# A change to a kernel

A Trainium2 kernel in Tile. Each change is traced through the code before it is run; then its result is given, and at the end why.

## The inputs

From the reference program:

~~~python
kernel_name = 'mk_flamingo_gated_d4_seqx_r8_c29ca9'
~~~

The reference program's inputs, by name, type and shape:

~~~text
x: float32 [16, 56, 256]
ctx_512: float32 [16, 1500, 64]
g_xattn: float32 [4]
g_ffn: float32 [4]
L0_xattn_Wq: float32 [256, 256]
L0_xattn_Wkv_expand: float32 [512, 64]
L0_xattn_Wout: float32 [256, 256]
L0_ffn_Wg: float32 [16, 256]
L0_ffn_W1: float32 [16, 176, 256]
L0_ffn_W2: float32 [16, 256, 176]
L0_ffn_W3: float32 [16, 176, 256]
L0_ffn_W1s: float32 [352, 256]
L0_ffn_W2s: float32 [256, 352]
L0_ffn_W3s: float32 [352, 256]
L1_xattn_Wq: float32 [2048, 256]
L1_xattn_w_kc_q: float32 [16, 128, 192]
L1_xattn_w_kc_kv: float32 [16, 128, 64]
L1_xattn_W_qr: float32 [16, 192, 64]
L1_xattn_W_kr: float32 [16, 64, 64]
L1_xattn_Wo: float32 [256, 2048]
L1_ffn_weight: float8_e4m3fn [256, 256]
L1_ffn_weight_scale: float32 []
L1_ffn_input_scale: bfloat16 []
L2_xattn_Wq: float32 [2048, 256]
L2_xattn_w_kc_q: float32 [16, 128, 192]
L2_xattn_w_kc_kv: float32 [16, 128, 64]
L2_xattn_W_qr: float32 [16, 192, 64]
L2_xattn_W_kr: float32 [16, 64, 64]
L2_xattn_Wo: float32 [256, 2048]
L2_ffn_router_w: float32 [256, 8]
L2_ffn_gate_w: float32 [8, 256, 512]
L2_ffn_up_w: float32 [8, 256, 512]
L2_ffn_down_w: float32 [8, 512, 256]
L3_xattn_Wq: float32 [2048, 256]
L3_xattn_w_kc_q: float32 [16, 128, 192]
L3_xattn_w_kc_kv: float32 [16, 128, 64]
L3_xattn_W_qr: float32 [16, 192, 64]
L3_xattn_W_kr: float32 [16, 64, 64]
L3_xattn_Wo: float32 [256, 2048]
L3_ffn_router_w: float32 [16, 256]
L3_ffn_expert_bias: float32 [16]
L3_ffn_gate_proj: float32 [16, 256, 224]
L3_ffn_up_proj: float32 [16, 256, 224]
L3_ffn_down_proj: float32 [16, 224, 256]
~~~

## The kernel

This version passes the check below. Parts that the changes do not touch are left out, as marked.

~~~python
from contextlib import ExitStack, contextmanager
import numpy as np
import concourse.bass as bass
import concourse.tile as tile
from concourse import mybir
from concourse._compat import with_exitstack
from concourse.masks import make_identity
F32 = mybir.dt.float32
BF16 = mybir.dt.bfloat16
I32 = mybir.dt.int32
U8 = mybir.dt.uint8
AF = mybir.ActivationFunctionType
ALU = mybir.AluOpType
AX = mybir.AxisListType
PSUM = bass.MemoryType.PSUM
B, S, D = 16, 56, 256
L, DC = 1500, 64
H = 16
TP = 2 * S
NT = B // 2
KP, KC = 125, 12
# ... lines 22 to 32 stand in the diff
    shape = list(ap.shape)
    shape[axis] = n
    return ap.to_broadcast(shape)
@with_exitstack
def flamingo_kernel(ctx: ExitStack, tc: tile.TileContext, d: dict, out: bass.AP):
    nc = tc.nc
    x_d = d["x"].rearrange("(t p) c -> p t c", p=TP)
    out_d = out.rearrange("(t p) c -> p t c", p=TP)
    const = ctx.enter_context(tc.tile_pool(name="const", bufs=1))
    wpool = ctx.enter_context(tc.tile_pool(name="wpool", bufs=2))
    stat = ctx.enter_context(tc.tile_pool(name="stat", bufs=2))
    psm = ctx.enter_context(tc.tile_pool(name="psm", bufs=2, space=PSUM))
    in_order = tc.keep_in_program_order
    def misc():
        return psm.tile([128, 512], F32, tag="m", name="m_ps")
    lent = [None]
    def room(n):
        return misc()[:, 0:n] if lent[0] is None else lent[0][:, QT : QT + n]
# ... lines 51 to 54 left out
    def load_constants():
        in_order(nc.gpsimd.dma_start(small, d["small"]))
# ... lines 57 to 63 left out
    small = const.tile([128, C_N], F32, name="small")
    xnT = const.tile([128, 2, NT, TP], F32, name="xnT")
    ones = const.tile([128, 128], F32, name="ones")
    nc.vector.memset(ones, 1.0)
    onesb = const.tile([128, 512], BF16, name="onesb")
    nc.vector.memset(onesb, 1.0)
    def occupy(n):
        ps = misc()
        for _ in range(n):
            in_order(nc.tensor.matmul(ps, onesb[:, 0:128], onesb, start=True, stop=True))
    dram = ctx.enter_context(tc.tile_pool(name="dram", bufs=1, space=bass.MemoryType.DRAM))
    rows = dram.tile([16 * CT, 128, DX], F32, name="rows")
    results = dram.tile([B * S, 4, D], F32, name="results")
    turned_kv = dram.tile([NT, 128, L], F32, name="turned_kv")
    def inverse_root(pool, var, n=1):
# ... lines 79 to 81 left out
        in_order(nc.vector.tensor_scalar(v[:, 0], var, EPS, None, ALU.add))
        in_order(nc.vector.tensor_scalar(half, v[:, 0].bitcast(I32), 1, None, ALU.logical_shift_right))
        in_order(nc.vector.tensor_scalar(y.bitcast(I32), half, -1.0, float(0x5F3759DF), ALU.mult, ALU.add))
        in_order(nc.vector.tensor_scalar(v[:, 0], v[:, 0], -0.5, None, ALU.mult))
        yield "X"
        for i in range(3):
# ... lines 88 to 92 left out
            in_order(nc.vector.scalar_tensor_tensor(y, v[:, 1], 1.5, y, ALU.add, ALU.mult))
# ... lines 94 to 98 left out
    def rest_of(root):
        while True:
            try:
                next(root)
            except StopIteration as e:
                return e.value
    class Normed:
# ... lines 106 to 113 left out
        def root(self, t):
            rstd = self.pool.tile([TP, 2], F32, name="nrstd", bufs=4)
            in_order(nc.vector.tensor_scalar(rstd, self.mv[:, :, 1], EPS, None, ALU.add))
            in_order(nc.scalar.activation(rstd, rstd, AF.Sqrt))
            self.kept[t] = self.mv, rstd
        def apply(self, t):
            mv, rstd = self.kept.pop(t)
            self.xn = self.pool.tile([TP, 2, D], F32, name="nxn")
            in_order(nc.vector.reciprocal(rstd, rstd))
            for u in range(2):
                in_order(nc.vector.tensor_scalar(
                    self.xn[:, u, :], x[:, t + u, :], mv[:, u, 0:1], rstd[:, u : u + 1], ALU.subtract, ALU.mult
                ))
        def turn(self, t, o=None):
            ps = misc()[:, 0 : 4 * TP].rearrange("p (k u c) -> p k u c", k=2, u=2)
            for u in range(2):
                for k in range(2):
                    in_order(nc.tensor.transpose(ps[:, k, u, :], self.xn[:, u, k * 128 : (k + 1) * 128], ident[0:TP, 0:TP]))
            in_order(nc.scalar.copy(xnT[:, :, t : t + 2, :] if o is None else o, ps))
    class Next:
# ... lines 134 to 140 left out
        def absorb(self, *gs):
            todo = [absorbing(self.l, g, self.G, self.pool, self.made, in_order) for g in gs]
            while todo:
                todo = [a for a in todo if next(a, self) is not self]
        def tile(self, t):
            n = self.normed
            n.stats(t)
            if t % 2 == 0 and t > 0:
                n.apply(t - 2)
                n.turn(t - 2)
            if t % 2 == 1:
                n.root(t - 1)
            if t == NT - 1:
                n.apply(t - 1)
                n.turn(t - 1)
    def load_heads(name, src, g):
        p, m, *rest = src.shape
        n = m // (H // 2)
        size = n * int(np.prod(rest))
# ... lines 160 to 165 left out
    def load_absorbed(l, g):
        loaded[l, g] = [
            load_heads(n, d[f"L{l}_{n}"], g)
            for n in ("wqr", "wkr", "wkc", "wq", "wkv", "wo")
        ]
    def absorbing(l, g, G, pool, made, pin):
        if (l, g) not in loaded:
            load_absorbed(l, g)
        wqr, wkr, wkc, wq, wkv, wo = loaded.pop((l, g))
        bufs = {1: 4, 2: 5, 3: 4}[l]
        if l == 2:
            M = pool.tile([128, 2, 3 * 128], F32, name="Mr", bufs=bufs)
            for k in range(2):
                ps = misc()[:, 0 : 2 * DQ].rearrange("p (j c) -> p j c", j=2)
# ... lines 180 to 185 left out
            ps = misc()
# ... lines 187 to 192 left out
        else:
            ps = misc()
# ... lines 195 to 202 left out
            ps = misc()
# ... lines 204 to 207 left out
            ps = misc()
# ... lines 209 to 216 left out
        ps = misc()
# ... lines 218 to 221 left out
    def spread(qT, ps, g, half, scalar=False, pin=lambda i: i):
        pv = ps.rearrange("p (t b s) -> p t b s", t=4, b=2)
        for a in range(2):
            qv = qT[:, 4 * half : 4 * half + 4, :].rearrange("p t (a s h) -> p t a h s", a=2, s=S)[:, :, a, g, :]
            for b in range(2):
# ... lines 227 to 233 left out
                copied.append(i)
    def queries(l, qT, G, pp, made):
        with ExitStack() as st:
# ... lines 237 to 252 left out
            def project_roped(g, half, M):
                rs = []
                for c in range(3):
# ... lines 256 to 265 left out
                    nc.gpsimd.tensor_tensor(r, r, o, ALU.add)
                    rs.append(r.rearrange("p n s -> p (n s)"))
# ... lines 268 to 278 left out
            for g, half in [(g, half) for half in range(2) for g in range(n)] + [(g, half) for g in range(n, H // 2) for half in range(2)]:
                if g + 1 >= n and half == (0 if g >= n else 1) and g + 1 < H // 2:
                    for _ in absorbing(l, g + 1, G, pp, made, lambda i: i):
                        pass
# ... lines 283 to 294 left out
        def late():
            if l == 2:
                return
            ps = misc()[:, 0 : 4 * TP]
# ... lines 299 to 304 left out
    def attention_mha(router, roping, sh):
        with ExitStack() as st:
# ... lines 307 to 336 left out
            mask = load("mask", [128, S], d["causal"], nc.gpsimd)
# ... lines 338 to 340 left out
            in_order(nc.gpsimd.tensor_copy(maskb, bcast(mask, 1, 8)))
            in_order(nc.gpsimd.memset(qT[:, :, B * S :], 0.0))
            in_order(nc.gpsimd.memset(kbs[1], 0.0))
            for i in range(2):
                for b in range(2):
                    in_order(nc.gpsimd.tensor_copy(vbs[i][:, b, :, 32:34], bcast(small[0:TP, C_M : C_M + 2], 1, H // 2)))
            router.load_weights()
            wo = load("wo", [128, 2, D], d["L0_wo"], nc.gpsimd)
            clear = clear_rows(ap1)
            for _ in range(6):
                next(clear)
# ... lines 352 to 364 left out
            def keep_keys(t):
                ps = made.pop(("k", t))
# ... lines 367 to 376 left out
            def keep_values(t):
                pv = made.pop(("v", t)).rearrange("p (b g a c) -> p b g a c", b=2, g=H // 2, a=2)
                for a in range(2):
                    in_order(nc.scalar.activation(vbs[t % 2][:, :, :, 16 * a : 16 * a + 16], pv[:, :, :, a, :], AF.Copy, scale=small[0:TP, C_M + a : C_M + a + 1]))
# ... lines 381 to 410 left out
            class Pair:
# ... lines 412 to 433 left out
                def shift(self):
                    self.mx = ap.tile([128, 2, 8], F32, name="mx")
                    self.p = ap.tile([128, 2, 8, S], F32, name="p0")
                    for u in range(2):
                        in_order(nc.vector.tensor_reduce(self.mx[:, u], self.s[u], AX.X, ALU.max))
                        in_order(nc.vector.tensor_tensor(self.p[:, u], self.s[u], bcast(self.mx[:, u], 2, S), ALU.subtract))
                def exps(self):
                    in_order(nc.scalar.activation(self.p, self.p, AF.Exp))
                def turned(self):
                    self.pT = ap.tile([TP, H // 2, 128], F32, name="pT0")
                    self.ps = []
                    for u in range(2):
# ... lines 446 to 448 left out
                        self.ps.append(ps)
# ... lines 450 to 452 left out
                def values(self):
                    self.c = misc()
# ... lines 455 to 465 left out
                def turn_context(self):
                    ps = misc()
# ... lines 468 to 471 left out
                def project(self):
                    self.o = misc()[0:TP, 0:D]
                    for k in range(2):
                        in_order(nc.tensor.matmul(self.o, self.ctxT[:, k].rearrange("p b s -> p (b s)"), wo[:, k, :], start=k == 0, stop=k == 1))
                def add(self):
                    in_order(nc.vector.scalar_tensor_tensor(
                        x[:, self.t, :], self.o, gates[0:TP, 0:1], x[:, self.t, :], ALU.mult, ALU.add
                    ))
            batches = [router.token_tiles(t, 2) for t in range(0, NT, 2)]
            def route(i, *phases):
                for k in phases:
                    if (i - k) % 2 == 0 and 0 <= (i - k) // 2 < len(batches):
                        next(batches[(i - k) // 2])
            pairs = [Pair(t) for t in range(NT)]
            def at(i):
# ... lines 487 to 496 left out
            for i in range(NT + 1):
                new, cur = at(i), at(i - 1)
# ... lines 499 to 526 left out
                if cur:
                    cur.project()
                    cur.add()
# ... lines 530 to 533 left out
                for _ in range(5):
                    next(clear, None)
# ... lines 536 to 546 left out
    def attention_mla(l, nxt, router=None, behind=None, tail=None):
        with ExitStack() as st:
            if router is not None:
                router.load_weights()
            def keys_again(t):
                kvTs[t] = kp.tile([128, L], F32, name="kvT")
# ... lines 553 to 566 left out
            dram_rd = st.enter_context(tc.tile_pool(name=f"a{l}d", bufs=3, space=bass.MemoryType.DRAM))
# ... lines 568 to 575 left out
            def keys(t, z):
# ... lines 577 to 580 left out
                if z == 0:
                    kvTs[t] = kp.tile([128, L], F32, name="kvT")
                ps = misc()
# ... lines 584 to 590 left out
            class Step:
# ... lines 592 to 612 left out
                def exps0(self):
                    self.p = [ap.tile([QT, L], F32, name=f"p{b}") for b in range(2)]
# ... lines 615 to 627 left out
                def invert(self):
# ... lines 629 to 633 left out
                    in_order(nc.gpsimd.tensor_tensor(d[:, 0:1], d[:, 0:1], d[:, 1:2], ALU.add))
                    in_order(nc.gpsimd.tensor_tensor(d[:, 2:3], d[:, 2:3], d[:, 0:1], ALU.add))
# ... lines 636 to 641 left out
                def turned(self, n):
# ... lines 643 to 645 left out
                    ps = sp0[n - 1] if 1 <= n <= 3 else misc()
# ... lines 647 to 658 left out
                def values(self):
                    lent[0] = misc()
# ... lines 661 to 666 left out
                def keep(self):
                    for a in range(2):
                        lo, hi = max(self.j * QT, 448 * a), min((self.j + 1) * QT, 448 * (a + 1))
                        for b in range(2):
                            if lo < hi:
                                cols = slice(lo - self.j * QT, hi - self.j * QT)
                                in_order(nc.vector.tensor_tensor(
                                    ctxs[self.t][64 * a : 64 * a + 64, b, lo - 448 * a : hi - 448 * a],
# ... lines 675 to 678 left out
            def project(t):
                ctxT = ctxs.pop(t)
# ... lines 681 to 684 left out
                in_order(nc.vector.scalar_tensor_tensor(x[:, t, :], ps[0:TP, 0:D], gates[0:TP, l : l + 1], x[:, t, :], ALU.mult, ALU.add))
# ... lines 686 to 692 left out
            def at(i):
# ... lines 694 to 697 left out
            def go(slot):
                nonlocal wanted
                if wanted[0] == slot:
                    wanted = next(after, "none")
            for k in range(n + 2):
                new, turn, val = at(k), at(k - 1), at(k - 2)
                if k == 1:
                    for _ in late:
                        pass
# ... lines 707 to 717 left out
                if k == 0:
                    late = late()
                    next(late, None)
# ... lines 721 to 724 left out
                if val:
                    val.values()
                    val.keep()
                for i in range(6):
# ... lines 729 to 731 left out
                    if turn:
                        turn.turned(i)
                    if i == 1:
                        if pending:
                            for _ in after:
                                pass
                            after, wanted, pending = pending, "Z", None
                        go("Z")
                    if turn:
                        turn.keep_turned(i)
# ... lines 742 to 744 left out
                if tail is not None and k > 0:
                    next(behind, None)
                    next(behind, None)
# ... lines 748 to 750 left out
            for _ in after:
                pass
            after = pending
            if tail is None:
                for _ in after:
                    pass
            else:
                next(after)
                next(after)
            return after
    class Roping:
# ... lines 762 to 770 left out
        def parts(self):
            hd = DC // 2
            for t in range(NT):
# ... lines 774 to 776 left out
                        self.rot[:, :, :, mine], kv[:, t, :, :, other], bcast(self.sin[:, :, mine], 2, 2), ALU.mult
                    ))
                    yield
                for c in (slice(0, KC // 2), slice(KC // 2, KC)):
                    in_order(nc.vector.tensor_tensor(kv[:, t, c], kv[:, t, c], bcast(self.cos[:, c], 2, 2), ALU.mult))
                    yield
                for c in (slice(0, KC // 2), slice(KC // 2, KC)):
                    in_order(nc.vector.tensor_tensor(kv[:, t, c], kv[:, t, c], self.rot[:, c], ALU.add))
                    yield
    class Router:
# ... lines 787 to 793 stand in the diff
                self.bias = keep.tile([TP, self.n_e], F32, name="bias")
            self.total = None
            self.sent = []
        def load_weights(self):
            in_order(nc.gpsimd.dma_start(self.wr, d[f"L{self.l}_wr"]))
            if self.l == 3:
                in_order(nc.gpsimd.dma_start(self.bias, d["L3_bias"].to_broadcast([TP, self.n_e])))
        def token_tile(self, t):
            l, n_e, top, pool = self.l, self.n_e, self.top, self.pool
            st = pool.tile([TP, 6], F32, name="st")
# ... lines 804 to 807 left out
            xr = pool.tile([TP, top, DX], F32, name="xr")
            yield "X"
            in_order(nc.vector.tensor_scalar(xr[:, 0, 0:D], x[:, t, :], mv[:, 0:1], rstd, ALU.subtract, ALU.mult))
            yield "Z"
            c = C_D4 + 4 * t if top == 4 else C_D1 + t
            in_order(nc.gpsimd.tensor_copy(xr[:, :, D : D + 1], small[0:TP, c : c + top].unsqueeze(2)))
# ... lines 814 to 816 left out
            xt = pool.tile([128, 2, TP], F32, name="xt")
            in_order(nc.vector.tensor_copy(xt, ps.rearrange("p (k c) -> p k c", k=2)))
            yield "X"
            for j in range(1, top):
# ... lines 821 to 824 left out
            for k in range(2):
                in_order(nc.tensor.matmul(lg, xt[:, k, :], self.wr[:, k, :], start=k == 0, stop=k == 1))
# ... lines 827 to 830 left out
            else:
                in_order(nc.vector.tensor_tensor(p, lg, self.bias, ALU.add))
# ... lines 833 to 839 left out
            if l == 2:
                in_order(nc.vector.tensor_scalar(p, p, 1.0, None, ALU.add))
# ... lines 842 to 852 left out
            in_order(nc.gpsimd.tensor_tensor(gt, gt, eq, ALU.add))
            yield "X"
            in_order(nc.vector.tensor_reduce(rank, gt, AX.X, ALU.add))
            sel = pool.tile([TP, n_e], F32, name="sel")
            in_order(nc.vector.tensor_scalar(sel, rank, float(top), None, ALU.is_lt))
            total = pool.tile([TP, n_e], F32, name="total", bufs=2)
            if t > 0:
                in_order(nc.vector.tensor_tensor(total, sel, self.total, ALU.add))
            else:
                in_order(nc.vector.tensor_copy(total, sel))
            yield "Z"
            before = room(n_e)[0:TP]
            in_order(nc.tensor.matmul(before, small[0:TP, C_U : C_U + TP], sel, start=True, stop=t == 0))
            if t > 0:
                in_order(nc.tensor.matmul(before, ones[0:TP, 0:TP], self.total, start=False, stop=True))
            self.total = total
            place = pool.tile([TP, n_e], F32, name="place")
            in_order(nc.vector.tensor_tensor(place, before, small[0:TP, C_BASE : C_BASE + n_e], ALU.add))
            yield "E"
            is_j = pool.tile([TP, top, n_e], F32, name="is_j")
            prod = pool.tile([TP, top, n_e], F32, name="prod")
            slot = pool.tile([TP, top], F32, name="slot")
            sloti = pool.tile([TP, top], I32, name="sloti")
            in_order(nc.vector.tensor_tensor(is_j, bcast(rank, 1, top), bcast(small[0:TP, C_J : C_J + top], 2, n_e), ALU.is_equal))
            in_order(nc.vector.tensor_tensor(prod, is_j, bcast(place, 1, top), ALU.mult))
            in_order(nc.vector.tensor_reduce(slot, prod, AX.X, ALU.add))
            in_order(nc.vector.tensor_copy(sloti, slot))
            flat = rows.rearrange("a p c -> (a p) c")
            for j in range(top):
                i = nc.gpsimd.indirect_dma_start(
                    flat[0 : n_e * CT * 128, :], bass.IndirectOffsetOnAxis(ap=sloti[:, j : j + 1], axis=0), xr[:, j, :], None
# ... lines 884 to 886 left out
                self.sent.append(i)
                in_order(i)
            in_order(nc.vector.tensor_tensor(is_j, is_j, bcast(p, 1, top), ALU.mult))
            in_order(nc.vector.tensor_reduce(self.weight[:, t, :], is_j, AX.X, ALU.add))
            yield "end"
        def token_tiles(self, t, n):
            n_e, top, pool = self.n_e, self.top, self.pool
# ... lines 894 to 901 left out
            next(rstd)
            next(rstd)
            yield
            rstd = rest_of(rstd)
            xr = tmp("xr", top, DX, bufs=2)
            for u in range(n):
                in_order(nc.vector.tensor_scalar(
                    xr[:, u, 0, 0:D], x[:, t + u, :], mv[:, u, 0:1], rstd[:, u : u + 1], ALU.subtract, ALU.mult
                ))
            yield
            ps = misc()
            for u in range(n):
# ... lines 914 to 916 left out
                c = C_D4 + 4 * (t + u)
                in_order(nc.gpsimd.tensor_copy(xr[:, u, :, D : D + 1], small[0:TP, c : c + top].unsqueeze(2)))
            in_order(nc.scalar.copy(xnT[:, :, t : t + n, :], ps[:, 0 : 2 * n * TP].rearrange("p (u k c) -> p k u c", u=n, k=2)))
            yield
            lg = misc()[0:TP, 0 : n * n_e].rearrange("p (u e) -> p u e", u=n)
# ... lines 922 to 927 left out
            in_order(nc.vector.tensor_tensor(p, lg, bcast(top_p, 2, n_e), ALU.subtract))
            in_order(nc.scalar.activation(p, p, AF.Exp))
            yield
            in_order(nc.vector.tensor_reduce(sum_p, p, AX.X, ALU.add))
# ... lines 932 to 938 left out
            in_order(nc.vector.tensor_tensor(gt, gt, eq, ALU.add))
            in_order(nc.vector.tensor_reduce(rank, gt, AX.X, ALU.add))
            yield
            for u in range(n):
                in_order(nc.scalar.copy(xr[:, u, 1:top, 0:D], bcast(xr[:, u, 0, 0:D], 1, top - 1)))
            yield
            in_order(nc.vector.tensor_scalar(sel, rank, float(top), None, ALU.is_lt))
            total = tmp("total", n_e, bufs=2)
            so_far = [self.total]
            for u in range(n):
                if so_far[u] is None:
                    in_order(nc.vector.tensor_copy(total[:, u], sel[:, u]))
                else:
                    in_order(nc.vector.tensor_tensor(total[:, u], sel[:, u], so_far[u], ALU.add))
                so_far.append(total[:, u])
            self.total = so_far[n]
            yield
            before = misc()[0:TP, 0 : n * n_e].rearrange("p (u e) -> p u e", u=n)
            for u in range(n):
                in_order(nc.tensor.matmul(before[:, u, :], small[0:TP, C_U : C_U + TP], sel[:, u, :], start=True, stop=so_far[u] is None))
                if so_far[u] is not None:
                    in_order(nc.tensor.matmul(before[:, u, :], ones[0:TP, 0:TP], so_far[u], start=False, stop=True))
            yield
            is_j, prod = tmp("is_j", top, n_e), tmp("prod", top, n_e)
            place, slot = tmp("place", n_e), tmp("slot", top)
            in_order(nc.vector.tensor_tensor(is_j, bcast(rank, 2, top), bcast(bcast(small[0:TP, C_J : C_J + top], 2, n_e), 1, n), ALU.is_equal))
            sloti = pool.tile([TP, 2, top], I32, name="sloti")[:, 0:n]
            in_order(nc.vector.tensor_tensor(place, before, bcast(small[0:TP, C_BASE : C_BASE + n_e], 1, n), ALU.add))
            in_order(nc.vector.tensor_tensor(prod, is_j, bcast(place, 2, top), ALU.mult))
            in_order(nc.vector.tensor_reduce(slot, prod, AX.X, ALU.add))
            in_order(nc.vector.tensor_copy(sloti, slot))
            flat = rows.rearrange("a p c -> (a p) c")
            for u in range(n):
                for j in range(top):
                    i = nc.gpsimd.indirect_dma_start(
                        flat[0 : n_e * CT * 128, :], bass.IndirectOffsetOnAxis(ap=sloti[:, u, j : j + 1], axis=0), xr[:, u, j, :], None
                    )
                    for o in self.sent:
                        tc.declare_no_dep(i.ins, o.ins, reason="different rows: a place is given once")
                    self.sent.append(i)
                    in_order(i)
# ... lines 980 to 995 stand in the diff
            pos = pool.tile([n_c, 1], F32, name="pos")
# ... lines 997 to 1002 stand in the diff
            in_order(nc.tensor.matmul(ps[0:1, 128:129], ones[0:n_c, 0:1], left[:, 1:2], start=True, stop=True))
            self.tab = keep.tile([1, 2, n_t], I32, name="tab")
            in_order(nc.vector.tensor_copy(self.tab, ps[0:1, 0:128].rearrange("p (i n) -> p i n", i=2)[:, :, 0:n_t]))
            self.live = keep.tile([1, 1], I32, name="live")
            in_order(nc.vector.tensor_copy(self.live, ps[0:1, 128:129]))
            ps = misc()
# ... lines 1009 to 1014 stand in the diff
                nc.vector.tensor_reduce(red, self.weight, AX.X, ALU.add)
                nc.vector.reciprocal(red, red)
                nc.vector.tensor_tensor(self.weight, self.weight, bcast(red, 2, self.top), ALU.mult)
            nc.vector.tensor_scalar(self.weight, self.weight, gates[0:TP, 4 + self.l : 5 + self.l], None, ALU.mult)
    def clear_rows(pool):
        zero = pool.tile([128, DX], F32, name="zero")
        in_order(nc.gpsimd.memset(zero, 0.0))
        for e in range(16):
            in_order(nc.sync.dma_start(rows[e * CT : (e + 1) * CT].rearrange("c p x -> p c x"), bcast(zero, 1, CT)))
# ... lines 1024 to 1030 stand in the diff
            right = st.enter_context(ExitStack())
            side = {"side": "right"} if l == 0 else {}
            def pool(name, bufs, **kw):
                stack = right if "side" in kw else st
                return stack.enter_context(tc.tile_pool(name=f"f{l}{name}", bufs=bufs, reuse_waits="tile", **kw))
            pw, pp = pool("w", 4, **side), pool("", 3, **side)
            ps_h = pool("h", 2 if l == 2 else 4, space=PSUM)
            ps_o = pool("o", 2, space=PSUM)
            def load_number(i, c, m):
                return nc.values_load(
                    r.tab[0:1, c, i : i + 1],
                    engines=[mybir.EngineType.SP],
                    min_val=0,
# ... lines 1044 to 1061 stand in the diff
                    in_order(nc.tensor.transpose(ps[:, k * 128 : (k + 1) * 128], xt[:, k * 128 : (k + 1) * 128], ident))
# ... lines 1063 to 1069 stand in the diff
                for k in range(2):
                    for s in range(nb):
                        n = 2 * ff // nb
                        in_order(nc.tensor.matmul(ps[:, s, 0:n], xT[:, k, :], wgu[:, k, s * n : (s + 1) * n], start=k == 0, stop=k == 1))
                gu = ps[:, :, 0 : 2 * ff // nb]
                g, u = (gu[:, 0, :], gu[:, 1, :]) if nb == 2 else (gu[:, 0, 0:ff], gu[:, 0, ff : 2 * ff])
                act = pp.tile([128, ff], F32, name="act")
                in_order(nc.scalar.activation(act, g, AF.Silu))
                in_order(nc.vector.tensor_tensor(act, u, act, ALU.mult))
                return act
            def turn_hidden(h):
                ps = misc()
                for f in range(nf):
                    in_order(nc.tensor.transpose(ps[0:ft, f * 128 : (f + 1) * 128], h[:, f * ft : (f + 1) * ft], ident))
                hT = pp.tile([ft, nf, 128], F32, name="hT")
                in_order(nc.vector.tensor_copy(hT.rearrange("p n c -> p (n c)"), ps[0:ft, 0 : nf * 128]))
# ... lines 1086 to 1088 left out
            def down(hT, wd, to):
                ps = ps_o.tile([128, D], F32, name="y_ps")
                for f in range(nf):
                    in_order(nc.tensor.matmul(ps, hT[:, f, :], wd[:, f, :], start=f == 0, stop=f == nf - 1))
                y = pp.tile([128, D], F32, name="y", bufs=6)
                in_order(nc.scalar.copy(y, ps))
                i = nc.gpsimd.indirect_dma_start(
                    flat, bass.IndirectOffsetOnAxis(ap=to[:, 0:1], axis=0), y, None, bounds_check=B * S * top - 1, oob_is_err=False
                )
                for o in sent:
                    tc.declare_no_dep(i.ins, o.ins, reason="different rows: a token's choice has one place")
                sent.append(i)
                in_order(i)
            between = []
            if l == 0:
# ... lines 1104 to 1107 left out
                next(last)
                next(before)
                next(last)
                next(before)
                now[0][0]()
                next(before)
                for _ in range(4):
                    next(last)
                now[1][0]()
                for _ in range(3):
# ... lines 1118 to 1150 stand in the diff
                if i % 4 == 3 and between:
                    for work in between.pop(0):
                        work()
                every, ahead = (1, n_sure - 4 - i) if l == 0 else (2, n_sure - 3 - i)
                if ahead >= 0 and ahead % every == 0 and ahead // every < len(by_pe):
                    t = by_pe[len(by_pe) - 1 - ahead // every]
# ... lines 1157 to 1172 stand in the diff
            else:
                pd = pool("d", 1)
                r.finish_weights()
# ... lines 1176 to 1187 stand in the diff
            pt = pool("t", NT, **side)
            back = []
            for t in range(NT):
                back.append(pt.tile([TP, top, D], F32, name="back"))
                in_order(nc.sync.dma_start(back[t], flat[t * TP * top : (t + 1) * TP * top].rearrange("(p j) c -> p j c", j=top)))
            occupy({0: 4, 2: 20, 3: 30}[l])
            sums = {}
            def add_up(t):
                if t not in by_pe:
                    return
# ... lines 1198 to 1201 left out
                for j in range(top):
                    in_order(nc.tensor.matmul(ps, diag[t][:, j, :], back[t][:, j, :], start=j == 0, stop=j == top - 1))
# ... lines 1204 to 1206 left out
            for t in range(NT):
# ... lines 1208 to 1210 left out
                if t in by_pe:
                    in_order(nc.vector.tensor_tensor(x[:, t, :], x[:, t, :], sums.pop(t), ALU.add))
                else:
                    for j in range(top):
                        in_order(nc.vector.scalar_tensor_tensor(x[:, t, :], y[:, j, :], r.weight[:, t, j : j + 1], x[:, t, :], ALU.mult, ALU.add))
# ... lines 1216 to 1221 left out
    class Shared:
        def __init__(self, keep):
            self.w = [
                (keep.tile([128, 2, 2, 176], F32, name=f"swgu{e}"), keep.tile([88, 2, D], F32, name=f"swd{e}")) for e in range(2)
            ]
        def load(self):
            for e, (wgu, wd) in enumerate(self.w):
                in_order(nc.sync.dma_start(wgu, d["L0_wgu"][16 + e]))
                in_order(nc.sync.dma_start(wd, d["L0_wd"][16 + e]))
# ... lines 1231 to 1233 left out
        def parts(self, e, half):
            wgu, wd = self.w[e]
            made = {}
            def multiply(f):
# ... lines 1238 to 1240 left out
                for s in range(2):
                    ps = self.ps_h.tile([88, 4 * TP], F32, tag="gu_ps", name="sgu_ps")
                    for k in range(2):
                        in_order(nc.tensor.matmul(
                            ps,
                            wgu[:, k, s, f * 88 : (f + 1) * 88],
# ... lines 1247 to 1250 left out
                    made[f].append(ps)
# ... lines 1252 to 1255 left out
            def down(v):
                ps = self.ps_o.tile([TP, D], F32, tag="y_ps", name="sy_ps")
                for f in range(2):
                    in_order(nc.tensor.matmul(ps, made["hT"][:, f, v * TP : (v + 1) * TP], wd[:, f, :], start=f == 0, stop=f == 1))
                t = 4 * half + v
                in_order(nc.vector.scalar_tensor_tensor(x[:, t, :], ps, gates[0:TP, 4:5], x[:, t, :], ALU.mult, ALU.add))
            def both(v):
                down(v)
                down(v + 1)
            return [[lambda f=f: multiply(f), lambda f=f: activate(f)] for f in range(2)] + [[lambda v=v: both(v)] for v in (0, 2)]
    def fp8_matrix(w8, sc):
        with tc.tile_pool(name="f1d", bufs=1, side="right", reuse_waits="tile") as p1:
# ... lines 1268 to 1280 left out
            in_order(nc.vector.tensor_scalar(bits, mag, 960.0, None, ALU.add))
# ... lines 1282 to 1285 left out
            in_order(nc.vector.tensor_scalar(w8, val, -(2.0**-6), None, ALU.add))
# ... lines 1287 to 1291 left out
            in_order(nc.vector.tensor_tensor(w8, w8, val, ALU.add))
# ... lines 1293 to 1295 left out
            in_order(nc.vector.scalar_tensor_tensor(w8, tmp, 1.0, w8, ALU.add, ALU.mult))
# ... lines 1297 to 1305 left out
    def fp8_tile(t, w8, sc, pool):
# ... lines 1307 to 1312 left out
        def apply(mv, rstd):
            v = pool.tile([TP, D], F32, name="xn")
            in_order(nc.vector.tensor_scalar(v, x[:, t, :], mv[:, 0:1], rstd, ALU.subtract, ALU.mult))
            return v
        def turn(v, o):
            ps = room(2 * TP).rearrange("p (k c) -> p k c", k=2)
            for k in range(2):
                in_order(nc.tensor.transpose(ps[:, k, :], v[:, k * 128 : (k + 1) * 128], ident[0:TP, 0:TP]))
            in_order(nc.vector.tensor_copy(o, ps))
# ... lines 1322 to 1331 left out
        in_order(nc.vector.tensor_tensor(v, v, c, ALU.add))
        in_order(nc.vector.tensor_tensor(v, v, c, ALU.subtract))
        yield "Z"
        x8 = pool.tile([128, 2, TP], F32, name="x8T")
        turn(v, x8)
        yield "Z!"
        ps = room(D)[0:TP]
        for k in range(2):
            in_order(nc.tensor.matmul(ps, x8[:, k, :], w8[:, k, :], start=k == 0, stop=k == 1))
        in_order(nc.vector.scalar_tensor_tensor(x[:, t, :], ps, sc[0:TP, 3:4], x[:, t, :], ALU.mult, ALU.add))
# ... lines 1342 to 1347 left out
        turn(v, xnT[:, :, t, :])
    @contextmanager
    def routed(l):
        with tc.tile_pool(name=f"r{l}c", bufs=1) as keep, ExitStack() as temporary:
            yield Router(l, keep, temporary)
    with tc.tile_pool(name="rope", bufs=1) as rope, routed(0) as r:
# ... lines 1354 to 1357 left out
    with ExitStack() as keep:
        f1w = keep.enter_context(tc.tile_pool(name="f1w", bufs=1, reuse_waits="tile"))
        matrix = f1w.tile([128, 2, D], F32, name="w8"), f1w.tile([128, 4], F32, name="sc")
        parts8 = keep.enter_context(tc.tile_pool(name="f1c", bufs=1, reuse_waits="tile"))
        left = attention_mla(1, nxt, behind=fp8_matrix(*matrix), tail=lambda t: fp8_tile(t, *matrix, parts8))
# ... lines 1363 to 1365 left out
        for slot in left:
# ... lines 1367 to 1369 left out
        for _ in left:
            pass
# ... lines 1372 to 1380 left out
def _rope_tables(n, dim):
    inv = (np.float32(1.0) / np.float32(10000.0) ** (np.arange(0, dim, 2, dtype=np.float32) / np.float32(dim))).astype(np.float32)
    f = np.arange(n, dtype=np.float32)[:, None] * inv[None, :]
    sin, cos = np.repeat(np.sin(f), 2, axis=-1), np.repeat(np.cos(f), 2, axis=-1)
    half = dim // 2
    sin = np.concatenate([-sin[:, :half], sin[:, half:]], axis=-1)
    return sin.astype(np.float32), cos.astype(np.float32)
def _constants():
    sin_k, cos_k = _rope_tables(L, DC)
    sin_q, cos_q = _rope_tables(S, DQ)
    a, b = np.arange(64), np.arange(32)
    chunks = np.stack([np.concatenate([a, a + 96]), np.concatenate([b + 64, b + 64, b + 160, b + 160])])
    i = np.arange(S)
    causal = np.where(i[None, :] <= i[:, None], 0.0, NEG).astype(np.float32)
    e = np.arange(16)
    tri = (e[None, :] < e[:, None]).astype(np.float32)
    small = np.zeros((128, C_N), np.float32)
    p = np.arange(128)
    small[:, C_U : C_U + TP] = p[:, None] < np.arange(TP)[None, :]
    small[:, C_BASE : C_BASE + 16] = np.arange(16) * CT * 128
    small[:, C_J : C_J + 4] = np.arange(4)
    token = np.arange(NT)[None, :] * TP + p[:, None]
# ... lines 1403 to 1412 stand in the diff
        "small": small,
        "sin_k": sin_k.reshape(KP, KC, DC),
        "cos_k": cos_k.reshape(KP, KC, DC),
        "sin_q": sin_q.T[chunks].transpose(1, 0, 2),
        "cos_q": cos_q.T[chunks].transpose(1, 0, 2),
        "causal": np.concatenate([causal, np.zeros((64 - S, S), np.float32)] * 2, axis=0),
        "tri": np.broadcast_to(tri, (TP, 16, 16)),
    }
def _gate_up(gate, up):
    e, _, f = gate.shape
    return np.stack([gate.reshape(e, 2, 128, f), up.reshape(e, 2, 128, f)], axis=3).transpose(0, 2, 1, 3, 4)
def _down(w, ft):
    e, f, _ = w.shape
    return w.reshape(e, f // ft, ft, D).transpose(0, 2, 1, 3)
def _rows(w):
    return w.reshape(2, 128, -1).transpose(1, 0, 2)
def _arrange(i):
    a = {
        "x": i["x"].reshape(B * S, D),
        "ctx": i["ctx_512"].reshape(NT, 2, KP, KC, DC).transpose(0, 2, 3, 1, 4),
        "keys0": i["ctx_512"].reshape(NT, 2, L, DC)[:, :, 0:S].transpose(1, 2, 0, 3),
# ... lines 1434 to 1437 left out
    wide = np.zeros((H, 32, D + DC), np.float32)
# ... lines 1439 to 1444 left out
    for l in (1, 2, 3):
        p = f"L{l}_xattn_"
        a[f"L{l}_wq"] = i[p + "Wq"].reshape(H, 128, D).transpose(1, 0, 2)
        wkc = i[p + "w_kc_q"]
        if l == 2:
            order = np.concatenate([np.arange(0, 64), np.arange(96, 160), np.arange(64, 96), np.arange(160, 192)])
            a[f"L{l}_wkc"] = wkc.transpose(1, 0, 2)[:, :, order]
        else:
            a[f"L{l}_wkc"] = wkc.transpose(2, 0, 1).reshape(2, 96, H, 128).transpose(1, 2, 0, 3)
        wqr = i[p + "W_qr"]
        if l == 2:
            wqr = wqr[:, order, :].reshape(8, 2, DQ, 64).transpose(1, 3, 0, 2)
            both = np.zeros((2, 64, 8, 2, 128), np.float32)
# ... lines 1458 to 1460 left out
            a[f"L{l}_wqr"] = both.reshape(128, 8, 2, 128)
        else:
            a[f"L{l}_wqr"] = wqr.reshape(H, 2, 96, 64).transpose(2, 0, 1, 3)
        blocks = np.zeros((2, 64, 8, 2, 64), np.float32)
        for j in range(2):
            blocks[j, :, :, j, :] = i[p + "W_kr"].reshape(8, 2, 64, 64)[:, j].transpose(2, 0, 1)
        a[f"L{l}_wkr"] = blocks.reshape(128, 8, 128)
        a[f"L{l}_wkv"] = i[p + "w_kc_kv"].transpose(1, 0, 2)
        a[f"L{l}_wo"] = i[p + "Wo"].T.reshape(H, 128, D).transpose(1, 0, 2)
    w1 = np.concatenate([i["L0_ffn_W1"], i["L0_ffn_W1s"].reshape(2, 176, D)]).transpose(0, 2, 1)
    w3 = np.concatenate([i["L0_ffn_W3"], i["L0_ffn_W3s"].reshape(2, 176, D)]).transpose(0, 2, 1)
    w2 = np.concatenate([i["L0_ffn_W2"].transpose(0, 2, 1), i["L0_ffn_W2s"].T.reshape(2, 176, D)])
# ... lines 1473 to 1475 left out
    a["L1_w8"] = np.ascontiguousarray(i["L1_ffn_weight"].T).view(np.uint8)
# ... lines 1477 to 1486 left out
def kernel(**inputs):
    import concourse.bacc as bacc
    from concourse.bass_utils import run_bass_kernel_spmd
    given = {k: np.asarray(v) for k, v in inputs.items()}
    arrays = {k: np.ascontiguousarray(v) for k, v in {**_arrange(given), **_constants()}.items()}
# ... lines 1492 to 1501 left out
~~~

## The check

Each version is built for the chip and then run in the instruction-level simulator with its race detector on. The run must end, and the outputs must be finite and agree with the reference within bounds. A version can fail by a data race, a semaphore race, a deadlock, NaN or inf, wrong values, a read of memory that it has not written, or a refusal by the build. The simulator fills memory that was never written with NaN and refuses most reads of bytes that still belong to an earlier tile. Tile gives a tile its slot at its first write; tiles of one tag take their slots in the order in which the code first writes them, while other ready work may be reordered; a deadlock over slots is found when the kernel is built. The race detector takes semaphore waits and drains, with what follows from them, as order. Queue order serves between TensorE's matmuls and transposes, except in the row-tile case below; on another engine it does not order a compute instruction's write after an earlier compute instruction's read, whatever the distance. It also counts as data races, when nothing orders them, two engines on one PSUM bank and 32-partition quadrant, reads included; two matmuls from different row tiles of one tiling mode into one bank and quadrant; and two Pool instructions in which different Q7 cores both read or both write the same 16 partitions, the cores being counted from each operand's start partition. A wait on an engine's compute instruction covers its earlier compute instructions. Most reads of SBUF or PSUM bytes last written under another tensor's name are refused, padding included.

## Change 1, to the kernel above

~~~diff
--- before.py
+++ after.py
@@ -22,11 +22,11 @@
 DQ = 192
 QT = 128
 EPS = 1e-5
-MOE = {0: (16, 88, 2, 4, 43, 34), 2: (8, 128, 4, 1, 14, 8), 3: (16, 112, 2, 4, 43, 36)}
+MOE = {0: (16, 88, 2, 4, 2, 22, 1), 2: (8, 128, 4, 1, 1, 6, 0), 3: (16, 112, 2, 4, 2, 22, 5)}
 CT = 7
 DX = D + 1
 FAR = 65536.0
-C_U, C_BASE, C_J, C_D4, C_D1, C_ROW, C_C, C_E, C_CAND, C_P, C_M, C_N = 0, 112, 128, 132, 164, 172, 215, 216, 217, 218, 219, 221
+C_U, C_BASE, C_J, C_D4, C_D1, C_ROW, C_C, C_E, C_CAND, C_P, C_M, C_N = 0, 112, 128, 132, 164, 172, 215, 217, 218, 219, 221, 223
 NEG = -1.0e30
 def bcast(ap, axis, n):
     ap = ap.unsqueeze(axis)
@@ -787,7 +787,7 @@
         def __init__(self, l, keep, temporary):
             self.l, self.keep, self.temporary = l, keep, temporary
             self.pool = temporary.enter_context(tc.tile_pool(name=f"r{l}", bufs=1))
-            self.n_e, _, _, self.top, self.n_t, self.n_sure = MOE[l]
+            self.n_e, _, _, self.top, self.fixed, self.n_t, _ = MOE[l]
             self.wr = keep.tile([128, 2, self.n_e], F32, name="wr")
             self.weight = keep.tile([TP, NT, self.top], F32, name="weight")
             if l == 3:
@@ -980,16 +980,26 @@
             in_order(nc.vector.tensor_tensor(is_j, is_j, bcast(p, 2, top), ALU.mult))
             in_order(nc.vector.tensor_reduce(self.weight[:, t : t + n, :], is_j, AX.X, ALU.add))
             yield "end"
+        def fixed_masks(self):
+            n_e = self.n_e
+            ps = misc()[:, 0:n_e]
+            in_order(nc.tensor.matmul(ps, ones[0:TP, :], self.total, start=True, stop=True))
+            self.fixed_mask = self.keep.tile([128, n_e, self.fixed], F32, name="fmask")
+            for c in range(self.fixed):
+                in_order(nc.vector.tensor_scalar(self.fixed_mask[:, :, c], ps, small[:, C_P + c : C_P + c + 1], FAR, ALU.is_le, ALU.mult))
         def table(self):
             n_e, n_t, pool, keep = self.n_e, self.n_t, self.pool, self.keep
             n_c = n_e * CT
+            c_c = C_C + 2 - self.fixed
             rep = pool.tile([TP, n_e, CT], F32, name="rep")
             in_order(nc.vector.tensor_copy(rep, bcast(self.total, 2, CT)))
+            yield
             ps = misc()
             in_order(nc.tensor.matmul(ps[0:n_c, 0:1], rep.rearrange("p e c -> p (e c)"), ones[0:TP, 0:1], start=True, stop=True))
             left = pool.tile([n_c, 2], F32, name="left")
-            in_order(nc.vector.tensor_scalar(left[:, 0:1], ps[0:n_c, 0:1], small[0:n_c, C_C : C_C + 1], None, ALU.subtract))
+            in_order(nc.vector.tensor_scalar(left[:, 0:1], ps[0:n_c, 0:1], small[0:n_c, c_c : c_c + 1], None, ALU.subtract))
             in_order(nc.vector.tensor_scalar(left[:, 1:2], left[:, 0:1], 0.0, None, ALU.is_gt))
+            yield
             ps = misc()
             in_order(nc.tensor.matmul(ps[0:n_c, 0:1], small[0:n_c, C_U : C_U + n_c], left[:, 1:2], start=True, stop=True))
             hot = pool.tile([n_c, 2, n_t], F32, name="hot")
@@ -997,6 +1007,7 @@
             in_order(nc.vector.tensor_copy(pos, ps[0:n_c, 0:1]))
             in_order(nc.vector.tensor_scalar(hot[:, 0, :], small[0:n_c, C_ROW : C_ROW + n_t], pos, left[:, 1:2], ALU.is_equal, ALU.mult))
             in_order(nc.vector.tensor_scalar(hot[:, 1, :], hot[:, 0, :], left[:, 0:1], None, ALU.mult))
+            yield
             ps = misc()
             for i, c in enumerate((C_E, C_CAND)):
                 in_order(nc.tensor.matmul(ps[0:1, i * 64 : i * 64 + n_t], small[0:n_c, c : c + 1], hot[:, 0, :], start=True, stop=True))
@@ -1009,6 +1020,7 @@
             in_order(nc.tensor.matmul(ps[:, 0:n_t], ones[0:n_c, :], hot[:, 1, :], start=True, stop=True))
             self.mask = keep.tile([128, n_t], F32, name="mask")
             in_order(nc.vector.tensor_scalar(self.mask, ps[:, 0:n_t], small[:, C_P : C_P + 1], FAR, ALU.is_le, ALU.mult))
+            yield
         def finish_weights(self):
             if self.l == 3:
                 red = self.pool.tile([TP, NT], F32, name="red")
@@ -1024,7 +1036,9 @@
             yield
     def moe(r, nxt=None, tail=None, rest=None, sh=None):
         l = r.l
-        n_e, ft, nf, top, n_t, n_sure = MOE[l]
+        n_e, ft, nf, top, fixed, n_t, sure = MOE[l]
+        n_fixed = n_e * fixed
+        n_sure = n_fixed + sure
         ff = ft * nf
         nb = -(-2 * ff // 512)
         with ExitStack() as st:
@@ -1044,18 +1058,30 @@
                     max_val=m - 1,
                     skip_runtime_bounds_check_because="a sum over a column with at most one 1, of numbers below the bound",
                 )
+            held = {}
             def load_weights(i):
-                e = load_number(i, 0, n_e)
+                k = i // fixed if i < n_fixed else i
+                if k in held:
+                    return held[k]
+                at = k if i < n_fixed else load_number(i - n_fixed, 0, n_e)
                 wgu = pw.tile([128, 2, 2 * ff], F32, name="wgu")
                 wd = pw.tile([ft, nf, D], F32, name="wd")
-                in_order(nc.sync.dma_start(wgu, d[f"L{l}_wgu"][bass.ds(e, 1)].rearrange("o p k s f -> p (o k) (s f)")))
-                in_order(nc.sync.dma_start(wd, d[f"L{l}_wd"][bass.ds(e, 1)].rearrange("o p n c -> p (o n) c")))
-                return wgu, wd
+                in_order(nc.sync.dma_start(wgu, d[f"L{l}_wgu"][bass.ds(at, 1)].rearrange("o p k s f -> p (o k) (s f)")))
+                in_order(nc.sync.dma_start(wd, d[f"L{l}_wd"][bass.ds(at, 1)].rearrange("o p n c -> p (o n) c")))
+                held[k] = wgu, wd
+                return held[k]
             def load_rows(i):
-                a = load_number(i, 1, n_e * CT)
+                if i < n_fixed:
+                    a = i // fixed * CT + i % fixed
+                else:
+                    a = load_number(i - n_fixed, 1, n_e * CT)
                 xt = pw.tile([128, DX], F32, name="xrow")
                 in_order(nc.sync.dma_start(xt, rows[bass.ds(a, 1)].rearrange("o p c -> (o p) c")))
                 return xt
+            def mask_of(i):
+                if i < n_fixed:
+                    return r.fixed_mask[:, i // fixed, i % fixed : i % fixed + 1]
+                return r.mask[:, i - n_fixed : i - n_fixed + 1]
             def turn(i, xt):
                 ps = misc()
                 for k in range(2):
@@ -1063,7 +1089,7 @@
                 xT = pp.tile([128, 2, 128], F32, name="xT")
                 in_order(nc.scalar.copy(xT.rearrange("p k c -> p (k c)"), ps[:, 0:256]))
                 to = pp.tile([128, 1], I32, name="to", bufs=5)
-                in_order(nc.vector.tensor_scalar(to, xt[:, D : D + 1], r.mask[:, i : i + 1], None, ALU.add))
+                in_order(nc.vector.tensor_scalar(to, xt[:, D : D + 1], mask_of(i), None, ALU.add))
                 return xT, to
             def hidden(xT, wgu):
                 ps = ps_h.tile([128, nb, 512], F32, name="gu_ps")
@@ -1118,33 +1144,44 @@
                     next(last)
                 next(last)
                 next(last)
-                r.table()
+                r.fixed_masks()
+                for _ in r.table():
+                    pass
             else:
-                r.table()
+                for i in range(3):
+                    load_weights(i)
+                r.fixed_masks()
+                table = r.table()
             by_pe = {0: tuple(range(NT)), 2: (), 3: (0, 2, 4, 5, 6)}[l]
             diag = {}
-            def tiles(lo, hi, weights, loads, during=None):
-                for i in range(lo + len(loads), min(lo + 3, hi)):
-                    weights.append(load_weights(i))
-                    loads.append(load_rows(i))
-                xs, hs, hTs = {lo: turn(lo, loads[0])}, {}, {}
+            def tiles(lo, hi, during=None):
+                loads = {}
+                def prefetch(i):
+                    if i < hi and i not in loads:
+                        load_weights(i)
+                        loads[i] = load_rows(i)
+                    if i + 1 < min(hi, n_fixed):
+                        load_weights(i + 1)
+                for i in range(lo, min(lo + 3, hi)):
+                    prefetch(i)
+                xs, hs, hTs = {lo: turn(lo, loads.pop(lo))}, {}, {}
                 for i in range(lo, hi + 2):
-                    if i + 3 < hi:
-                        loads.append(load_rows(i + 3))
-                        weights.append(load_weights(i + 3))
+                    prefetch(i + 3)
                     if i < hi:
-                        hs[i] = hidden(xs[i][0], weights[i - lo][0])
+                        hs[i] = hidden(xs[i][0], load_weights(i)[0])
                     if lo + 1 <= i <= hi:
                         hTs[i - 1] = turn_hidden(hs.pop(i - 1))
                     if i + 1 < hi:
-                        xs[i + 1] = turn(i + 1, loads[i + 1 - lo])
+                        xs[i + 1] = turn(i + 1, loads.pop(i + 1))
                     if i >= lo + 2:
-                        down(hTs.pop(i - 2), weights[i - 2 - lo][1], xs.pop(i - 2)[1])
+                        down(hTs.pop(i - 2), load_weights(i - 2)[1], xs.pop(i - 2)[1])
                     if during:
                         during(i)
             def during(i):
                 if l == 2 and i == 3:
                     load_absorbed(3, 2)
+                if l > 0 and i > 0:
+                    next(table, None)
                 if rest:
                     next(rest, None)
                     next(rest, None)
@@ -1157,16 +1194,15 @@
                     diag[t] = pd.tile([TP, top, TP], F32, name=f"diag{t}")
                     for j in range(top):
                         in_order(nc.gpsimd.tensor_scalar(diag[t][:, j, :], ident[0:TP, 0:TP], r.weight[:, t, j : j + 1], None, ALU.mult))
-            weights, loads = [], []
             if l == 0:
-                weights = [load_weights(i) for i in range(3)]
+                for i in range(4):
+                    load_weights(i)
                 for part in now[0:2]:
                     part[1]()
                 for part in now[2:]:
                     for work in part:
                         work()
                 r.temporary.close()
-                loads = [load_rows(i) for i in range(3)]
                 rest = rest()
                 pd = pool("d", 1)
                 r.finish_weights()
@@ -1176,12 +1212,15 @@
                 occupy(14 if l == 3 else 8)
                 if l == 2:
                     nxt.absorb(0)
-            tiles(0, n_sure, weights, loads, during)
+            tiles(0, n_sure, during)
+            if l > 0:
+                for _ in table:
+                    pass
             for _ in rest or ():
                 pass
             live = nc.values_load(r.live[0:1, 0:1], min_val=0, max_val=n_t, skip_runtime_bounds_check_because="a count of the tiles")
-            with tc.If(live > n_sure):
-                tiles(n_sure, n_t, [], [])
+            with tc.If(live > sure):
+                tiles(n_sure, n_fixed + n_t)
             if nxt:
                 nxt.absorb(*((0, 1) if l == 0 else (1, 2)))
             right.close()
@@ -1403,10 +1442,11 @@
     small[:, C_D4 : C_D4 + 32] = (token[:, :, None] * 4 + np.arange(4)).reshape(128, 32)
     small[:, C_D1 : C_D1 + 8] = token
     small[:, C_ROW : C_ROW + 43] = np.arange(43)
-    small[:, C_C] = p % CT * 128
+    for fixed in (1, 2):
+        small[:, C_C + 2 - fixed] = np.where(p % CT < fixed, 1.0e6, p % CT * 128)
     small[:, C_E] = p // CT
     small[:, C_CAND] = p
-    small[:, C_P] = p
+    small[:, C_P], small[:, C_P + 1] = p, p - 128
     small[:, C_M] = p < S
     small[:, C_M + 1] = (p >= S) & (p < TP)
     return {
~~~

### Trace

1. Inventory.
 - MOE gains `fixed` and `sure`; the C_* columns shift (two C_C, two C_P, C_N 223).
 - Router reads `fixed`; new `fixed_masks` (tag "m" PSUM, `fmask` SBUF); `table` becomes a generator with four added yields and one final one.
 - `moe`: n_fixed = 32, 8, 32; n_sure = 33, 8, 37; `held` dictionary; static or register-held indices for weights and rows; `mask_of`; `tiles` prefetches through `held` and `loads`.
 - Calls: `fixed_masks` and `table` drained for l=0, stepped in `during` for l>0; the If becomes `live > sure`.
 - Constants: two C_C columns; `small[:, C_P], small[:, C_P + 1] = p, p - 128`.

2. Column layout. C_ROW is 172 to 214 (43 columns), C_C 215 to 216, C_E 217, C_CAND 218, C_P 219 to 220, C_M 221 to 222, C_N 223. No overlap. `c_c = C_C + 2 - self.fixed` gives 215 for fixed=2 and 216 for fixed=1, and the host loop writes those same columns.

3. Is n_t large enough? For top 4 there are 3584 assignments. An expert with 257 gives one extra tile and each further 128 gives another, at most 5 per expert. Five experts: 1285, remainder 2299, 17 more, 22 in all. Four are capped at 20, six give 21. So 22 holds. For l=2, 896 tokens give at most 6. Both counts agree.

4. Dynamic tiles with no entry. If live is 0, column 0 of `hot` is zero, so expert and row numbers are 0 and the mask is `0 <= p`, times FAR, for every p. All destinations pass the bounds check limit and are skipped. Fixed candidates get `left = count - 1e6`, not above 0, so they never enter the dynamic list.

5. Do the keys of `held` collide? Fixed keys are 0 to 15 (0 to 7 for l=2); dynamic keys start at 32 (or 8). They are disjoint.

6. Weight slots, pool "w" with 4 buffers, l=2 (one key per tile), the tightest case. At i=0, SP carries w3, r3, w4; wgu4 waits for hidden(0), wd4 for down(0) in trip i=2. At i=1 come r4 and w5, at i=2 r5 and w6. Before down(0), trip 2 runs hidden(2), turn_hidden(1) and turn(3), which need r2, w2 and r3, all ahead of wd4 on SP. turn(4) in trip 3 needs r4, behind wd4 only. wd5 waits for down(1) in trip 3 and r5 is first needed in trip 4. No cycle appears. With fixed=2, k4 is first loaded at i=4, after down(1) in trip 3 has ended the use of k0.

7. Is the table ready before its registers load? For l=2 the first dynamic index is 8, only after `for _ in table: pass`. For l=3 prefetch reaches 32 at i=29; `next(table, None)` has run from i=1, and five steps exhaust it. For l=0 it is drained at once. Each PSUM tile of `table` is read within the segment that wrote it.

8. `fixed_masks` operands. The matmul takes `ones[0:TP, :]` and `self.total`, giving each expert's count on all 128 partitions, in one bank. VectorE reads PSUM with a [128,1] SBUF scalar and an immediate, and writes fp32 in SBUF at a step of `fixed`. Legal, and every column of `fmask` is written before `mask_of` reads it.

9. What does the mask compute? Row p of the expert's tile c is candidate place 128c + p. It is empty when count <= 128c + p. The dynamic path shows the convention: `left = count - c*128`, then `left <= p`. For c=0 the new test is count <= p, as needed. For c=1 the column holds p - 128, so the test is count <= p - 128, with the right side from -128 to -1. A count is never negative, so the result is 0 for every row: the second fixed tile masks nothing. The needed threshold is p + 128.

10. Does an unmasked empty row do harm? Averages are 3584/16 = 224 per expert, so second tiles normally end with empty rows; a count of 224 leaves rows 96 to 127 empty. In layer 0 those rows come from `clear_rows`: all zero, column D included. Then `to = 0 + 0 = 0`, inside `bounds_check`, where FAR would have dropped it. A zero row gives silu(0)*0 = 0 and y = 0, so zeros are scattered to row 0 of `flat`, token 0's first choice. Unless that choice is written later, token 0 loses it.

11. Layer 3 is worse. The printed code shows one set of clears, begun in layer 0, so empty places of the second tile can keep tokens of earlier layers with their old destination numbers. Stale x goes through the wrong expert and lands on valid rows of `results`, which may overwrite the layer's own results. Finite, but wrong for many tokens. Layer 2 has fixed=1 and uses only column C_P, so it is unaffected.

12. Could this be met first as a race? Repeated destinations also make scatters collide, and `declare_no_dep` removes the order between them on the claim "different rows". The Trainium skill's DMA page says that with an index repeated in one indirect scatter only one writer's data stays, and that DMAs are not ordered except by semaphore. Whether the detector resolves the row numbers of an indirect scatter or accepts the declaration is not shown by the printed lines. The wrong data follow on any schedule for layer 3's stale rows; a reported race depends on that unseen treatment.

13. Weighing. Slots, table order, capacity and layout close. The `p - 128` column leaves every second fixed tile unmasked, in layers 0 and 3. No NaN arises, since every such row was cleared or holds older finite data. The forecast is a run that ends with finite, wrong outputs; a data race on `results` is the nearest alternative.

Verdict before the run: it gives wrong values (chance of passing: 3 in 100).

### Result

The version failed with a data race.

~~~text
RaceCondition: Single-core race (core 0)
WRITE(results_85) without proper synchronization with prior op WRITE(results_85) that updates DMASW7_49 to 80, but this WRITE only waited on DMASW7_49 >= 64. Both are SDMA packets (numbered per (queue, engine) ring, over the whole run, in the order their producers registered them): prior is packet #39 on SWDGE queue 0 (qPoolDynamic) engine 0; current is packets on SWDGE queue 0 (qPoolDynamic) engines 11,12,13,14,15 (#40 on engine 0): one is a single packet on engine 0 and the other is sprayed over several engines, of which that one is not known to move, alone, the bytes both touch, so no ring  [cut]
Prior Instruction I-1592 :  PL DMACopy wait:S[Activation_49]>=113 out=[dt.float32@results_85_set:[[256, 3584], [1, 256]]] in=[dt.float32@y_1588_set:[[256, 128], [1, 256]], dt.int32@to_1516_set:[[1, 128], [1, 1]], R[Pool_val_3583_1590]] queue=qPoolDynamic mode=Copy oob_is_err=False cce_op=AluOpType.bypass single_packet=False ant_dge_precooked=False  update:S[DMASW7_49]+=16
Current Instruction I-1622 :  PL DMACopy wait:S[Activation_49]>=116 out=[dt.float32@results_85_set:[[256, 3584], [1, 256]]] in=[dt.float32@y_1618_set:[[256, 128], [1, 256]], dt.int32@to_1535_set:[[1, 128], [1, 1]], R[Pool_val_3583_1620]] queue=qPoolDynamic mode=Copy oob_is_err=False cce_op=AluOpType.bypass single_packet=False ant_dge_precooked=False  update:S[DMASW0_49]+=16
~~~

## Trying a fix

Step 9 found it: `p - 128` leaves second fixed tiles unmasked. The scatters I-1592 (`y_1588`, `to_1516`) and I-1622 (`y_1618`, `to_1535`) therefore likely share rows of `results_85`; DMASW7_49 reaches 80, the wait covers 64. The message is cut. The column needs `p + 128`.

~~~diff
--- before.py
+++ after.py
@@ -1447,5 +1447,5 @@
     small[:, C_E] = p // CT
     small[:, C_CAND] = p
-    small[:, C_P], small[:, C_P + 1] = p, p - 128
+    small[:, C_P], small[:, C_P + 1] = p, p + 128
     small[:, C_M] = p < S
     small[:, C_M + 1] = (p >= S) & (p < TP)
~~~

With `count <= p + 128`, empty places of a second fixed tile get FAR and fall outside `bounds_check`, so the destinations are distinct again, as `declare_no_dep` claims. Only a host constant changes: instructions, slots and waits stay as they were, and the build had already passed. The remaining risk is a fault after the stopping point, in the stepped `table` or the dynamic tiles of layers 2 and 3; their counts and order close in the printed code. Chance of passing: 88 in 100.

The patched version passed the check.

The run confirms that the one constant was the whole failure under the check. It does not show at which row the two scatters met, and the patched version was not run on a chip. The patch cures the fault and gives up nothing of the change: both fixed tiles, the held weights and the stepped `table` remain. No second printed place has the slip.

## Why change 1 failed

One DMA's write is ordered behind another DMA's write only by a completion semaphore, by the Trainium skill's DMA page. `declare_no_dep` gives that order up on the claim of different rows, and for the empty rows of a tile only the mask kept the claim true; before the change every tile used `r.mask`, built from `left`. A chip would be harmed too: whichever write lands last stays, and a token's right result can be lost.

The trace in hindsight. Steps 9 to 11 reach the cause; steps 12 and 13 misrank its outcome. Step 12 says "Whether the detector resolves the row numbers of an indirect scatter or accepts the declaration is not shown", and step 13 puts wrong values first. The check's race detector takes semaphore waits and drains as order, and step 10 had already shown rows of different scatters going to row 0. A race found during the run stops it before outputs are compared.

Step 11's stale rows in layer 3 are the same fault, cured by the same line. Step 12's "on any schedule" is too strong: a stale row and the right row write one destination, and which of them stays depends on the order in which they land.

Step 1 miscounts `table`: the diff adds four yields in all, three between its parts and one at the end. Step 6 places w3 at i=0, but `prefetch(2)`, before the loop, already loads it through `load_weights(i + 1)`; the order on SP is the same, so its conclusion stands. Steps 3 and 4 hold.

To carry over. When a change to a mask or index makes scatters share a destination row, test every `declare_no_dep` whose reason was distinct rows: the unordered writes are reported before any wrong value is compared.
